# A change to a kernel

A Trainium2 kernel in raw Bass. Each change is traced through the code before it is run; then its result is given, and at the end why.

## The inputs

From the reference program:

~~~python
kernel_name = 'mk_hybrid_d4_jaxref_r8_b51f23'
~~~

The reference program's inputs, by name, type and shape:

~~~text
L0_attn_a_x: float32 [4, 1024, 128]
L0_attn_a_rms_w: float32 [128]
L0_attn_a_in_W: float32 [128, 512]
L0_attn_a_in_b: float32 [512]
L0_attn_a_conv_w: float32 [256, 4]
L0_attn_a_conv_b: float32 [256]
L0_attn_a_A_log: float32 [256, 16]
L0_attn_a_dbc_W: float32 [256, 48]
L0_attn_a_dbc_b: float32 [48]
L0_attn_a_dup_W: float32 [16, 256]
L0_attn_a_dup_b: float32 [256]
L0_attn_a_out_W: float32 [256, 128]
L0_attn_a_out_b: float32 [128]
L0_attn_b_W_attn: float32 [128, 384]
L0_attn_b_W_proj: float32 [128, 128]
L0_ffn_w_up: float32 [512, 128]
L0_ffn_w_down: float32 [128, 512]
L1_attn_a_wq: float32 [128, 128]
L1_attn_a_bq: float32 [128]
L1_attn_a_wk: float32 [128, 128]
L1_attn_a_bk: float32 [128]
L1_attn_a_wv: float32 [128, 128]
L1_attn_a_bv: float32 [128]
L1_attn_a_wo: float32 [128, 128]
L1_attn_a_bo: float32 [128]
L1_attn_b_Wq: float32 [128, 128]
L1_attn_b_bq: float32 [128]
L1_attn_b_Wk: float32 [128, 128]
L1_attn_b_bk: float32 [128]
L1_attn_b_Wv: float32 [128, 128]
L1_attn_b_bv: float32 [128]
L1_attn_b_Wo: float32 [128, 128]
L1_attn_b_bo: float32 [128]
L1_ffn_router_w: float32 [8, 128]
L1_ffn_expert_fc: float32 [8, 128, 512]
L1_ffn_expert_proj: float32 [8, 128, 512]
L2_attn_a_attn_W: float32 [128, 384]
L2_attn_a_attn_b: float32 [384]
L2_attn_a_out_W: float32 [128, 128]
L2_attn_a_out_b: float32 [128]
L2_attn_b_in_proj_w: float32 [800, 128]
L2_attn_b_conv_w: float32 [512, 4]
L2_attn_b_conv_b: float32 [512]
L2_attn_b_dt_bias: float32 [32]
L2_attn_b_A_log: float32 [32]
L2_attn_b_ln_w: float32 [256]
L2_attn_b_out_proj_w: float32 [128, 256]
L2_ffn_W1: float32 [512, 128]
L2_ffn_b1: float32 [512]
L2_ffn_W2: float32 [128, 512]
L2_ffn_b2: float32 [128]
L3_attn_a_Win: float32 [128, 128]
L3_attn_a_b_in: float32 [128]
L3_attn_a_Wg: float32 [128, 128]
L3_attn_a_bg: float32 [128]
L3_attn_a_Wout: float32 [128, 128]
L3_attn_a_bout: float32 [128]
L3_attn_a_convw: float32 [128, 3]
L3_attn_a_convb: float32 [128]
L3_attn_a_A: float32 [128, 16]
L3_attn_a_Wb: float32 [128, 16]
L3_attn_a_bb: float32 [16]
L3_attn_a_Wc: float32 [128, 16]
L3_attn_a_bc: float32 [16]
L3_attn_a_Wdt: float32 [128, 128]
L3_attn_a_bdt: float32 [128]
L3_attn_b_Wq: float32 [128, 64]
L3_attn_b_Wk: float32 [128, 16]
L3_attn_b_Wv: float32 [128, 32]
L3_attn_b_Wp: float32 [128, 128]
L3_attn_b_bp: float32 [128]
L3_ffn_w1_w: float32 [512, 128]
L3_ffn_w1_s: float32 [512]
L3_ffn_w2_w: float32 [512, 128]
L3_ffn_w2_s: float32 [512]
L3_ffn_h1_w: float32 [512, 512]
L3_ffn_h1_s: float32 [512]
L3_ffn_h2_w: float32 [512, 512]
L3_ffn_h2_s: float32 [512]
L3_ffn_w3_w: float32 [128, 512]
L3_ffn_w3_s: float32 [128]
~~~

## The kernel

This version passes the check below. Parts that the changes do not touch are left out, as marked.

~~~python
from contextlib import ExitStack, contextmanager
import numpy as np
import concourse.bass as bass
from concourse import mybir
ALU = mybir.AluOpType
ACT = mybir.ActivationFunctionType
AX = mybir.AxisListType
F32 = mybir.dt.float32
BF16 = mybir.dt.bfloat16
ds = bass.ds
LAYERS = list(range(16))
P = 128
B, S, D = 4, 1024, 128
T = B * S
NT = 512
TILES = T // NT
# ... lines 17 to 21 left out
def stage(nc, tag):
    with ExitStack() as ctx:
        sems = []
        def sb(name, shape, dt=F32):
            return ctx.enter_context(nc.sbuf_tensor(f"{tag}_{name}", shape, dt))
        def ps(name, shape):
            return ctx.enter_context(nc.psum_tensor(f"{tag}_ps_{name}", shape, F32))
        def sem(name):
            s = nc.alloc_semaphore(f"{tag}_{name}")
            sems.append(s)
            return s
# ... lines 33 to 35 left out
class Net:
    def __init__(self, nc, ctx, dram):
        self.nc, self.dram = nc, dram
        sb = lambda n, s, d=F32: ctx.enter_context(nc.sbuf_tensor(n, s, d))
        self.x = sb("x_res", [P, T])
        self.xn = sb("x_norm", [P, T])
        self.ident = sb("ident", [P, P])
        self.center = sb("center", [P, P])
        self.ones = sb("ones_over_1", [P, P])
        self.mean = sb("ones_over_d", [P, P])
        self.identb = sb("ident_bf16", [P, P], BF16)
        self.cols = sb("const_cols", [P, 8])
        self.ln_eps = self.cols[:, 0:1]
        self.rms_eps = self.cols[:, 1:2]
        self.one = self.cols[:, 2:3]
        self.zero = self.cols[:, 3:4]
        self.rms_floor = self.cols[:, 4:5]
def load_consts(net):
    nc = net.nc
    with stage(nc, "init") as (sb, ps, sem):
        loaded, made = sem("loaded"), sem("made")
        with nc.Block() as block:
            @block.sync
            def _(sp):
                sp.dma_start(net.x[:, :], net.dram["x"]).then_inc(loaded, 16)
                sp.dma_start(net.ident[:, :], net.dram["ident"]).then_inc(loaded, 16)
                sp.wait_ge(loaded, 32)
            @block.vector
            def _(dve):
                for j, v in enumerate((LN_EPS, RMS_EPS, 1.0, 0.0, RMS_FLOOR)):
                    nc.vector.memset(net.cols[:, j:j + 1], v)
                nc.vector.memset(net.ones[:, :], 1.0)
                nc.vector.memset(net.mean[:, :], 1.0 / D)
                dve.wait_ge(loaded, 32)
                nc.vector.tensor_scalar(net.center[:, :], net.ident[:, :], -1.0 / D, None, ALU.add)
                nc.vector.tensor_copy(net.identb[:, :], net.ident[:, :])
def store_out(net, out):
    nc = net.nc
    with stage(nc, "fin") as (sb, ps, sem):
        stored = sem("stored")
        with nc.Block() as block:
            @block.sync
            def _(sp):
                sp.dma_start(out, net.x[:, :]).then_inc(stored, 16)
                sp.wait_ge(stored, 16)
# ... lines 81 to 162 stand in the diff
    NW = P * FC * P
    with stage(nc, tag) as (sb, ps, sem):
        if rms_in:
            fac = sb("rms_factor", [P, T])
            layer_norm(net, tag + "_ln", ("div", RMS_FLOOR, fac))
        else:
            layer_norm(net, tag + "_ln")
        w = [sb("w_up", [P, FC * P]), sb("w_down", [P, FC * P])]
        wt = [sb("q_up", [P, FC * P]), sb("q_down", [P, FC * P])]
        neg = sb("below", [P, FC * P])
        absum = sb("abs_sum", [P, 2])
        thr = sb("threshold", [P, 4])
        bias = sb("biases", [P, 8])
        g = sb("hidden", [P, 2, FC, NT])
        gsq = sb("hidden_sq", [P, FC, NT])
        ssum = sb("sum_sq", [P, NT])
        y = sb("down", [P, T])
        msq = sb("mean_sq", [P, T]) if rms_in else None
        pw = ps("weight_sum", [P, NT])
        ph = ps("up", [P, 2, 2, NT])
        py = ps("down_acc", [P, 2, NT])
        pm = ps("ms_acc", [P, NT])
        w_in, abs_ready, wsum_ready, w_ready, chain = (sem(n) for n in (
            "weights_in", "abs_ready", "wsum_ready", "w_ready", "chain"))
        x_ready, up_ready, gelu_done, g_free = (sem(n) for n in (
            "x_ready", "up_ready", "gelu_done", "g_free"))
        ss_ready, dn_ready, dn_free, tail_a, tail_b = (sem(n) for n in (
            "ss_ready", "dn_ready", "dn_free", "tail_act", "tail_dve"))
        with nc.Block() as block:
            @block.sync
            def _(sp):
                sp.dma_start(w[0][:, :], net.dram[wup]).then_inc(w_in, 16)
                sp.dma_start(w[1][:, :].rearrange("p (k d) -> p k d", k=FC),
                             net.dram[wdn].rearrange("(k p) d -> p k d", p=P)).then_inc(w_in, 16)
                if b1:
                    sp.dma_start(bias[:, 0:4], net.dram[b1]).then_inc(w_in, 16)
                    sp.dma_start(bias[:, 4:5], net.dram[b2]).then_inc(w_in, 16)
            def down(pe, i, p):
                pe.wait_ge(gelu_done, 4 * i + 2 * p + 4)
                pe.wait_ge(dn_free, 2 * i + p + 1)
                for k in range(FC):
# ... lines 204 to 210 left out
            def _(pe):
# ... lines 212 to 214 left out
                with pe.Fori(0, TILES // 2) as i:
                    for p in range(2):
                        if rms_in:
                            pe.wait_ge(x_ready, 2 * i + p + 1)
                        for half in range(2):
                            pe.wait_ge(gelu_done, 4 * i + 2 * p + half + 1)
                            for c in range(2):
                                k = 2 * half + c
                                mm = nc.tensor.matmul(ph[:, half, c, :], wt[0][:, k * P:(k + 1) * P],
                                                      xn[:, ds((2 * i + p) * NT, NT)], start=True, stop=True)
# ... lines 225 to 229 left out
            def _(act):
                act.sem_inc(gelu_done, 2)
                with act.Fori(0, TILES // 2) as i:
                    for p in range(2):
                        act.wait_ge(g_free, 2 * i + p + 1)
                        for half in range(2):
                            act.wait_ge(up_ready, 4 * i + 2 * p + half + 1)
                            if b1:
                                for c in range(2):
                                    k = 2 * half + c
                                    a = nc.scalar.activation(g[:, p, k, :], ph[:, half, c, :],
                                                             ACT.Gelu, bias=bias[:, k:k + 1])
# ... lines 242 to 244 left out
                if rms_in:
                    nc.scalar.preload_act_table_set("natural_log_exp_and_others")
                    steps = ((ACT.Ln, {}), (ACT.Exp, dict(scale=0.5)), (ACT.Ln, dict(bias=net.rms_floor)),
                             (ACT.Exp, dict(scale=-1.0)))
                    for k, (func, more) in enumerate(steps):
                        for q in range(4):
                            if k == 0:
                                act.wait_ge(x_ready, TILES + 4 * (q + 1))
# ... lines 253 to 257 left out
            def _(dve):
                dve.wait_ge(w_in, 64 if b1 else 32)
                for m in range(2):
                    last = nc.vector.tensor_reduce(absum[:, m:m + 1], w[m][:, :], AX.X, ALU.add,
                                                   apply_absolute_value=True)
                last.then_inc(abs_ready, 1)
# ... lines 264 to 271 left out
                for m in range(2):
# ... lines 273 to 282 left out
                    nc.vector.tensor_tensor(wt[m][:, :], w[m][:, :], wt[m][:, :], ALU.add).then_inc(chain, 1)
# ... lines 284 to 288 left out
                if rms_in:
                    with dve.Fori(0, TILES) as i:
                        tok = ds(i * NT, NT)
                        nc.vector.tensor_tensor(xn[:, tok], xn[:, tok], fac[:, tok], ALU.mult).then_inc(x_ready, 1)
                with dve.Fori(0, TILES // 2) as i:
                    for p in range(2):
                        tok = ds((2 * i + p) * NT, NT)
                        if rms_in:
# ... lines 297 to 300 left out
                            nc.vector.tensor_tensor(gsq[:, 0:2, :], gsq[:, 0:2, :], gsq[:, 2:4, :], ALU.add).then_inc(chain, 1)
                            dve.wait_ge(chain, c0 + 2)
                            nc.vector.tensor_tensor(ssum[:, :], gsq[:, 0, :], gsq[:, 1, :], ALU.add).then_inc(chain, 1)
# ... lines 304 to 309 left out
                            dve.wait_ge(x_ready, TILES + (2 * i + p) * 2 + 2)
                        else:
                            dve.wait_ge(dn_ready, 2 * i + p + 1)
                            nc.vector.scalar_tensor_tensor(x[:, tok], py[:, p, :], bias[:, 4:5], x[:, tok],
                                                           ALU.add, ALU.add).then_inc(x_ready, 1)
# ... lines 315 to 317 left out
                if rms_in:
# ... lines 319 to 322 left out
                    for q in range(4):
                        part = slice(q * 2 * NT, (q + 1) * 2 * NT)
                        dve.wait_ge(tail_b, q + 1)
                        nc.vector.tensor_tensor(x[:, part], x[:, part], y[:, part], ALU.add)
HEADS = 16
# ... lines 328 to 330 left out
AHEAD = 24
TURN_COST = 1200
DECAY_SPAN = 384
def attention(net, tag, w, dq, scale, rope=False, alibi=False, decay=False, bias=False, out_bias=False):
    nc, x, xn, dram = net.nc, net.x, net.xn, net.dram
    R = HEADS * dq
# ... lines 337 to 343 left out
    with ExitStack() as ctx:
# ... lines 345 to 347 left out
        attn_project(net, tag, w, dq, rope, bias, decay, parts, v, qs, ks)
        attn_core(net, tag, w, dq, r0, scale, alibi, decay, parts, v, qs, ks, heads_out, sums)
    attn_output(net, tag, w, out_bias, heads_out, sums, rsums)
def attn_project(net, tag, w, dq, rope, bias, decay, parts, v, qs, ks):
    nc, xn, dram = net.nc, net.xn, net.dram
    R = HEADS * dq
    with stage(nc, tag + "_proj") as (sb, ps, sem):
# ... lines 355 to 368 left out
        with nc.Block() as block:
            @block.sync
            def _(sp):
                for j, n in enumerate(("wq", "wk", "wq_sw", "wk_sw")[:NW]):
                    sp.dma_start(ws[j][:, :], dram[w[n]]).then_inc(w_in, 16)
                    n_in[0] += 16
                    if bias:
                        sp.dma_start(bcol[0:R, j:j + 1], dram[w["b" + n[1:]]]).then_inc(w_in, 16)
# ... lines 377 to 379 left out
                if bias:
# ... lines 381 to 385 left out
                for b in range(B):
# ... lines 387 to 389 left out
                    for j, n in enumerate("qk"):
                        for slot in range(6):
                            sp.dma_start(parts[n].rearrange("(b h s d) t -> b s h d t", b=B, s=6, d=dq)[b, slot],
                                         part[0:R, j, PAIRS[slot][j], b * S:(b + 1) * S]).then_inc(stored, 16)
                sp.wait_ge(stored, 16 * 12 * B)
            @block.tensor
            def _(pe):
                pe.wait_ge(w_in, n_in[0])
                with pe.Fori(0, TILES) as i:
                    for j in range(2):
                        pe.wait_ge(mm_free, 2 * i + j + 1)
                        for m in range(j, NW, 2):
                            mm = nc.tensor.matmul(pq[:, m, :], ws[m][:, :], xn[:, ds(i * NT, NT)],
                                                  start=True, stop=True)
                        mm.then_inc(mm_ready, 1)
                for m in range(T // P):
                    if m % 4 == 0 and m >= 8:
                        pe.wait_ge(v_free, m // 4 - 1)
                    mm = nc.tensor.matmul(pv[:, m // 4 % 2, m % 4 * P:(m % 4 + 1) * P],
                                          xn[:, m * P:(m + 1) * P], wv[:, :], start=True, stop=True)
# ... lines 410 to 412 left out
            def _(dve):
# ... lines 414 to 418 left out
                with dve.Fori(0, B) as b:
                    for h in range(2):
                        for j in range(2):
# ... lines 422 to 424 left out
                            if rope:
                                nc.vector.scalar_tensor_tensor(t1[0:R, j, h, :], pq[0:R, j, :], bcol[0:R, j:j + 1],
                                                               tab[0:R, 0, h * NT:(h + 1) * NT], ALU.add, ALU.mult)
                                nc.vector.scalar_tensor_tensor(t2[0:R, j, h, :], pq[0:R, 2 + j, :], bcol[0:R, 2 + j:3 + j],
                                                               tab[0:R, 1, h * NT:(h + 1) * NT], ALU.add, ALU.mult
                                                               ).then_inc(made, 1)
                                dve.wait_ge(made, n + 1)
                                nc.vector.tensor_tensor(t1[0:R, j, h, :], t1[0:R, j, h, :], t2[0:R, j, h, :],
                                                        ALU.add).then_inc(val, 1)
                            elif bias:
                                nc.vector.tensor_scalar(t1[0:R, j, h, :], pq[0:R, j, :], bcol[0:R, j:j + 1], None,
                                                        ALU.add).then_inc(val, 1)
                            else:
                                nc.vector.tensor_copy(t1[0:R, j, h, :], pq[0:R, j, :]).then_inc(val, 1)
                            dve.wait_ge(val, n + 1)
                            dve.sem_inc(mm_free, 1)
                for m in range(T // P // 4):
                    dve.wait_ge(v_ready, m + 1)
                    for c in range(4):
# ... lines 444 to 446 left out
                        if bias:
                            a = nc.vector.tensor_tensor(dst, src, bv[:, :].rearrange("p (g h e) -> p g h e", g=4, e=8),
                                                        ALU.add)
# ... lines 450 to 453 left out
            def _(act):
                def first(b, m):
                    h, j = m // 2, m % 2
                    act.wait_ge(val, 4 * b + m + 1)
                    nc.scalar.activation(part[0:R, j, 0, ds(b * S + h * NT, NT)], t1[0:R, j, h, :],
                                         ACT.Copy).then_inc(hi, 1)
                def second(b, m):
                    h, j = m // 2, m % 2
                    act.wait_ge(rest, 4 * b + m + 1)
                    nc.scalar.activation(part[0:R, j, 1, ds(b * S + h * NT, NT)], t1[0:R, j, h, :],
# ... lines 464 to 471 left out
            def _(pool):
# ... lines 473 to 475 left out
                def remain(b, m):
                    h, j = m // 2, m % 2
                    pool.wait_ge(hi, 4 * b + m + 1)
                    nc.gpsimd.tensor_tensor(t1[0:R, j, h, :], t1[0:R, j, h, :], part[0:R, j, 0, ds(b * S + h * NT, NT)],
                                            ALU.subtract).then_inc(rest, 1)
                def third(b, m):
# ... lines 482 to 484 left out
                    nc.gpsimd.tensor_tensor(part[0:R, j, 2, tok], t1[0:R, j, h, :], part[0:R, j, 1, tok],
# ... lines 486 to 496 left out
def attn_core(net, tag, w, dq, r0, scale, alibi, decay, parts, v, qs, ks, heads_out, sums):
# ... lines 498 to 501 left out
    with stage(nc, tag + "_core") as (sb, ps, sem):
# ... lines 503 to 533 left out
        with nc.Block() as block:
# ... lines 535 to 595 left out
            def p2_scores(pe, n, u, kt, j):
                pe.wait_ge(b_free, 32 * n + 4 * kt + j + 1)
                for c in range(2):
                    a0, a1 = max(c * NT, kt * P), (c + 1) * NT
                    if a0 >= a1:
                        continue
# ... lines 602 to 635 left out
            def _(pe):
# ... lines 637 to 645 left out
                def one(n, u, i, left=2):
                    steps = iter([(1, k) for k in range(AHEAD, P1)] + [(1, P1)] + [(2, k) for k in range(AHEAD)])
                    at, spent, passed = next(steps), 0, 0
                    pe.wait_ge(m_in, 48 * n + 96)
                    for kt in range(KT):
                        for j in range(4):
                            p2_scores(pe, n, u, kt, j)
                            passed += P2_COST(kt)
                            while at and spent <= passed * P1_ALL / P2_ALL:
# ... lines 655 to 662 left out
                                at = next(steps, None)
# ... lines 664 to 673 left out
            def _(act):
                nc.scalar.preload_act_table_set("natural_log_exp_and_others")
                act.sem_inc(b_free, 2)
                def one(n):
                    for kt in range(KT):
                        for j in range(4):
# ... lines 680 to 682 left out
                            nc.scalar.activation(pt[:, kt % 2, j, kt * P:S], pb[j % 2][:, kt * P:S], ACT.Exp,
                                                 scale=scale).then_inc(b_free, 1)
# ... lines 685 to 757 left out
def attn_output(net, tag, w, out_bias, heads_out, sums, rsums):
    nc, x, dram = net.nc, net.x, net.dram
    with stage(nc, tag + "_out") as (sb, ps, sem):
# ... lines 761 to 764 left out
        py = ps("proj", [P, 2, NT])
# ... lines 766 to 768 left out
        with nc.Block() as block:
# ... lines 770 to 786 left out
            def _(dve):
# ... lines 788 to 791 left out
                def add(t):
                    tok = slice(t * NT, (t + 1) * NT)
                    dve.wait_ge(y_ready, t + 1)
                    if out_bias:
                        nc.vector.scalar_tensor_tensor(x[:, tok], py[:, t % 2, :], bo[:, 0:1], x[:, tok],
                                                       ALU.add, ALU.add).then_inc(y_free, 1)
                    else:
                        nc.vector.tensor_tensor(x[:, tok], py[:, t % 2, :], x[:, tok], ALU.add).then_inc(y_free, 1)
                for t in range(TILES):
# ... lines 801 to 805 left out
                    if t:
                        if t == 1:
                            dve.wait_ge(w_in, 32 if out_bias else 16)
                        add(t - 1)
                add(TILES - 1)
            @block.tensor
            def _(pe):
                pe.wait_ge(w_in, 32 if out_bias else 16)
                for t in range(TILES):
# ... lines 815 to 821 left out
def experts_ffn(net, tag, w):
    nc, x, xn, dram = net.nc, net.x, net.xn, net.dram
    NTOK = T // P
    layer_norm(net, tag + "_ln")
    with stage(nc, tag) as (sb, ps, sem):
# ... lines 827 to 832 left out
        with stage(nc, tag + "_route") as (sb2, ps2, sem2):
# ... lines 834 to 839 left out
            with nc.Block() as block:
# ... lines 841 to 847 left out
                def _(pe):
                    pe.wait_ge(routed, 16)
                    for m in range(NTOK):
                        mm = nc.tensor.matmul(pl[:, m, :], xn[:, m * P:(m + 1) * P], rw[:, :], start=True, stop=True)
# ... lines 852 to 861 left out
                def _(dve):
# ... lines 863 to 876 left out
                    for m in range(TILES):
# ... lines 878 to 884 left out
        py = ps("down", [P, NT])
        bc_ready, xm_ready, up_ready, relu_done, sq_done, dn_done, y_free = (sem(n) for n in (
            "mask", "masked", "up", "relu", "square", "down", "y_free"))
        E = EXPERTS
        with nc.Block() as block:
            @block.tensor
            def _(pe):
# ... lines 892 to 916 left out
                with pe.Fori(0, TILES) as i:
# ... lines 918 to 927 left out
            def _(act):
                act.sem_inc(relu_done, 2)
                with act.Fori(0, TILES) as i:
# ... lines 931 to 937 left out
            def _(dve):
# ... lines 939 to 942 left out
                def masked(i, e):
                    n = E * i + e
                    dve.wait_ge(bc_ready, n + 1)
                    nc.vector.tensor_tensor(xm[:, e % 2, :], pb[:, e % 2, :], xn[:, ds(i * NT, NT)],
                                            ALU.mult).then_inc(xm_ready, 1)
                with dve.Fori(0, TILES) as i:
# ... lines 949 to 961 left out
                    nc.vector.tensor_tensor(x[:, tok], py[:, :], x[:, tok], ALU.add).then_inc(y_free, 1)
def gated_ffn(net, tag):
    nc, x, xn, dram = net.nc, net.x, net.xn, net.dram
    layer_norm(net, tag + "_ln")
    with stage(nc, tag) as (sb, ps, sem):
# ... lines 967 to 972 left out
        with stage(nc, tag + "_gate") as (sb2, ps2, sem2):
# ... lines 974 to 976 left out
            with nc.Block() as block:
# ... lines 978 to 985 left out
                def _(pe):
                    pe.wait_ge(loaded, 96)
                    with pe.Fori(0, TILES) as i:
                        for k in range(HC):
                            pe.wait_ge(done, HC * i + k + 1)
                            for m in range(2):
                                mm = nc.tensor.matmul(pg[:, k % 2, m, :], w12[m][:, k * P:(k + 1) * P],
                                                      xn[:, ds(i * NT, NT)], start=True, stop=True)
                            mm.then_inc(ready, 1)
                @block.scalar
                def _(act):
                    act.wait_ge(loaded, 96)
                    nc.scalar.preload_act_table_set("silu_and_others")
                    with act.Fori(0, TILES) as i:
                        for k in range(HC):
                            act.wait_ge(ready, HC * i + k + 1)
                            act.wait_ge(done, HC * i + k + 1)
                            nc.scalar.activation(sg[:, k % 2, :], pg[:, k % 2, 0, :], ACT.Silu,
                                                 scale=sc[:, k:k + 1]).then_inc(silu, 1)
                @block.vector
                def _(dve):
                    dve.sem_inc(done, 2)
                    with dve.Fori(0, TILES) as i:
# ... lines 1009 to 1015 left out
        py = ps("out", [P, 2, NT])
        h_ready, h_done, y_ready, y_free = (sem(n) for n in ("hidden", "gelu", "y", "y_free"))
        with nc.Block() as block:
            @block.tensor
            def _(pe):
# ... lines 1021 to 1031 left out
                with pe.Fori(0, TILES // 2) as i:
# ... lines 1033 to 1043 left out
            def _(act):
                act.sem_inc(h_done, 4)
                with act.Fori(0, TILES // 2) as i:
                    for m in range(2):
                        for p in range(2):
                            for k in range(HC):
# ... lines 1050 to 1053 left out
                                nc.scalar.activation(g[m][:, p, k, :], ph[:, k, :], ACT.Gelu,
                                                     scale=sc[:, 8 + 4 * m + k:9 + 4 * m + k]).then_inc(h_done, 1)
            @block.vector
            def _(dve):
                dve.sem_inc(y_free, 2)
                dve.sem_inc(y_ready, 2)
                with dve.Fori(0, TILES // 2) as i:
                    for p in range(2):
                        tok = ds((2 * i + p) * NT, NT)
                        dve.wait_ge(y_ready, 2 * i + p + 3)
                        nc.vector.scalar_tensor_tensor(x[:, tok], py[:, p, :], sc[:, 16:17], x[:, tok],
                                                       ALU.mult, ALU.add).then_inc(y_free, 1)
NS = 16
def selective_ssm(net, tag, w, H, taps, left, rms, low_rank, a_is_log, residual):
    nc, x, xn, dram = net.nc, net.x, net.xn, net.dram
    PADDED = S + taps - 1
    with stage(nc, tag) as (sb, ps, sem):
# ... lines 1071 to 1081 left out
        with ExitStack() as fctx:
            fac = fctx.enter_context(nc.sbuf_tensor(f"{tag}_rms_factor", [P, T], F32)) if rms else None
            layer_norm(net, tag + "_ln", ("rsqrt", RMS_EPS, fac) if rms else None)
            ssm_input(net, tag, w, H, taps, left, rms, fac, gate, xs, cols, bin_, cvb, rmsw, cvw, acol, w_dbc, w_dt,
# ... lines 1086 to 1091 left out
def ssm_input(net, tag, w, H, taps, left, rms, fac, gate, xs, cols, bin_, cvb, rmsw, cvw, acol, w_dbc, w_dt, w_out,
              spread, loaded, PADDED):
    nc, x, xn, dram = net.nc, net.x, net.xn, net.dram
    with stage(nc, tag + "_in") as (sb, ps, sem):
# ... lines 1096 to 1103 left out
        with nc.Block() as block:
# ... lines 1105 to 1112 left out
            def _(pe):
                pe.wait_ge(loaded, 112)
                with pe.Fori(0, TILES // 2) as i:
                    for p in range(2):
                        tok = ds((2 * i + p) * NT, NT)
                        if rms:
                            pe.wait_ge(h_ready, 2 * i + p + 1)
                        for m in range(M):
                            n = (2 * i + p) * M + m
                            pe.wait_ge(p_free, n + 1)
                            nc.tensor.matmul(pp[:, (p * M + m) % 4, :], win[:, m * P:(m + 1) * P],
                                             hh[:, p, :] if rms else xn[:, tok], start=True, stop=True
                                             ).then_inc(p_ready, 1)
            @block.scalar
            def _(act):
# ... lines 1128 to 1131 left out
                with act.Fori(0, B) as b:
                    for p in range(2):
                        tok = ds((2 * b + p) * NT, NT)
                        for m in range(M):
                            act.wait_ge(p_ready, (2 * b + p) * M + m + 1)
                            src = pp[:, (p * M + m) % 4, :]
                            if m < H:
                                dst = xp[:, m, ds(b, 1), left + p * NT:left + (p + 1) * NT].rearrange("p o t -> p (o t)")
                                nc.scalar.activation(dst, src, ACT.Identity, bias=bin_[:, m:m + 1]).then_inc(p_free, 1)
                            else:
                                nc.scalar.activation(gate[:, m - H, tok], src, ACT.Silu,
                                                     bias=bin_[:, m:m + 1]).then_inc(p_free, 1)
# ... lines 1144 to 1148 left out
            def _(dve):
# ... lines 1150 to 1156 left out
                if rms:
                    with dve.Fori(0, TILES // 2) as i:
                        for p in range(2):
                            tok = ds((2 * i + p) * NT, NT)
                            dve.wait_ge(p_free, (2 * i + p) * M + 1)
                            nc.vector.scalar_tensor_tensor(hh[:, p, :], xn[:, tok], rmsw[:, 0:1], fac[:, tok],
                                                           ALU.mult, ALU.mult).then_inc(h_ready, 1)
                with dve.Fori(0, B) as b:
                    for h in range(H):
                        dve.wait_ge(p_free, 4 + (2 * b + 2) * M)
                        dve.wait_ge(xs_done, H * b + h + 1)
                        for k in range(taps):
                            src = xp[:, h, ds(b, 1), k:k + S].rearrange("p o t -> p (o t)")
                            last = k == taps - 1
                            dst = cv[:, 1 if last else 0, h, :]
                            if k == 0:
                                a = nc.vector.tensor_scalar(dst, src, cvw[:, h, 0:1], cvb[:, h:h + 1], ALU.mult, ALU.add)
                            else:
                                dve.wait_ge(chain, (H * b + h) * (taps - 1) + k + 1)
                                a = nc.vector.scalar_tensor_tensor(dst, src, cvw[:, h, k:k + 1], cv[:, 0, h, :],
                                                                   ALU.mult, ALU.add)
                            a.then_inc(conv if last else chain, 1)
def ssm_delta(net, tag, H, low_rank, a_is_log, xs, delta, bcp, dtb, dbb, acol, w_dbc, w_dt):
    nc = net.nc
    with stage(nc, tag + "_dt") as (sb, ps, sem):
# ... lines 1182 to 1191 left out
        with nc.Block() as block:
# ... lines 1193 to 1196 left out
            def _(pe):
                with pe.Fori(0, TILES // 2) as i:
# ... lines 1199 to 1213 left out
            def _(act):
                nc.scalar.preload_act_table_set("natural_log_exp_and_others")
                C = [0]
                if a_is_log:
                    nc.scalar.activation(acol[:, :, :], acol[:, :, :], ACT.Exp).then_inc(a_chain, 1)
                    C[0] = 1
                with act.Fori(0, TILES // 2) as i:
                    for p in range(2):
                        act.wait_ge(d_chain, 2 * (2 * i + p) + 1)
                        for h in range(H):
# ... lines 1224 to 1226 left out
                            nc.scalar.activation(ab[:, p, h, 1, :], ab[:, p, h, 0, :], ACT.Exp,
                                                 scale=-1.0).then_inc(a_chain, 1)
                            act.wait_ge(a_chain, 2 * q + C[0] + 2)
                            a = nc.scalar.activation(ab[:, p, h, 2, :], ab[:, p, h, 1, :], ACT.Ln, bias=net.one)
                        a.then_inc(l_done, 1)
            @block.vector
            def _(dve):
# ... lines 1234 to 1238 left out
                with dve.Fori(0, TILES // 2) as i:
                    for p in range(2):
# ... lines 1241 to 1243 left out
                        nc.vector.tensor_scalar(z[:, p, :], pz[:, p, :], dbb[:, 0:1], None, ALU.add).then_inc(z_done, 1)
# ... lines 1245 to 1255 left out
                    for p in range(2):
# ... lines 1257 to 1259 left out
                        for h in range(H):
                            a = nc.vector.tensor_scalar(mx[:, p, h, :], pd[:, p, h, :], dtb[:, h:h + 1], None,
                                                        ALU.add)
                        a.then_inc(d_chain, 1)
                        dve.wait_ge(l_done, t + 1)
                        nc.vector.scalar_tensor_tensor(delta[:, :, tok], mx[:, p, :, :], 0.0, ab[:, p, :, 2, :],
                                                       ALU.max, ALU.add).then_inc(d_chain, 1)
# ... lines 1267 to 1269 left out
def ssm_scan(net, tag, H, xs, delta, bcp, acol, spread):
    nc = net.nc
    R, RS = 2, 4
    NC = 3 - H
    with stage(nc, tag + "_scan") as (sb, ps, sem):
# ... lines 1275 to 1284 left out
        with nc.Block() as block:
# ... lines 1286 to 1324 left out
            def _(act):
# ... lines 1326 to 1332 left out
                with act.Fori(0, B) as b:
                    copy_b(b, 0)
                    for n in range(NS):
# ... lines 1336 to 1338 left out
                        for h in range(H):
# ... lines 1340 to 1342 left out
                            nc.scalar.activation(decay[:, (n * H + h) % R, :], delta[:, h, ds(b * S, S)], ACT.Exp,
                                                 scale=acol[:, h, n:n + 1]).then_inc(a_done, 1)
# ... lines 1345 to 1358 left out
            def _(dve):
                dve.sem_inc(scanned, R)
                dve.sem_inc(hc_done, RS)
                dve.sem_inc(y_done, R)
                dve.sem_inc(y_out, 1)
                def scan(q, m):
# ... lines 1365 to 1367 left out
                    nc.vector.tensor_tensor_scan(hs[:, m % RS, :], decay[:, m % R, :], bx[:, m % R, :], 0.0, ALU.mult,
                                                 ALU.add).then_inc(scanned, 1)
                def times_c(b, m):
# ... lines 1371 to 1374 left out
                    dve.wait_ge(scanned, q + 1 + R)
                    nc.vector.tensor_tensor(hc[:, m % R, :], hs[:, m % RS, :], pc[:, n % NC, :], ALU.mult).then_inc(hc_done, 1)
                with dve.Fori(0, B) as b:
# ... lines 1378 to 1382 left out
                    dve.wait_ge(y_done, H * NS * (b + 1) + R)
                    nc.vector.tensor_copy(xs[:, :, ds(b * S, S)], acc[:, :, :]).then_inc(y_out, 1)
def ssm_output(net, tag, H, y, gate, w_out, bout, residual):
    nc, x, xn = net.nc, net.x, net.xn
    with stage(nc, tag + "_out") as (sb, ps, sem):
        py = ps("proj", [P, 2, NT])
        gated, ready, free, added = sem("gated"), sem("ready"), sem("free"), sem("added")
        with nc.Block() as block:
# ... lines 1391 to 1406 left out
            def _(dve):
                if residual:
                    nc.vector.tensor_tensor(x[:, :], x[:, :], xn[:, :], ALU.add).then_inc(added, 1)
                    dve.wait_ge(added, 1)
                dve.sem_inc(free, 2)
                with dve.Fori(0, TILES // 2) as i:
                    for p in range(2):
                        tok = ds((2 * i + p) * NT, NT)
                        dve.wait_ge(ready, 2 * i + p + 1)
                        nc.vector.scalar_tensor_tensor(x[:, tok], py[:, p, :], bout[:, 0:1], x[:, tok],
                                                       ALU.add, ALU.add).then_inc(free, 1)
SSD_HEADS, SSD_P = 32, 8
UNITS = T // P
CPS = S // P
def ssd(net, tag):
    nc, x, xn, dram = net.nc, net.x, net.xn, net.dram
# ... lines 1423 to 1438 left out
def ssd_input(net, tag, xbc, zs, dt, w_out, PADDED, taps, DI):
    nc, xn, dram = net.nc, net.xn, net.dram
    with stage(nc, tag + "_in") as (sb, ps, sem):
# ... lines 1442 to 1451 left out
        with nc.Block() as block:
# ... lines 1453 to 1492 left out
            def _(dve):
# ... lines 1494 to 1497 left out
                for u in range(UNITS):
                    dve.wait_ge(z_silu, u + 1)
                    nc.vector.tensor_tensor(dt[:, u, :], pz[:, u % 2, DI:DI + SSD_HEADS], dtb[:, :],
                                            ALU.add).then_inc(z_free, 1)
                with dve.Fori(0, B) as b:
                    for m in range(4):
                        dve.wait_ge(p_free, 4 + 8 * b + 8)
                        dve.wait_ge(xs_done, 4 * b + m + 1)
                        for k in range(taps):
                            src = xbc[:, m, ds(b, 1), k:k + S].rearrange("p o t -> p (o t)")
                            last = k == taps - 1
# ... lines 1509 to 1516 left out
                            a.then_inc(conv if last else chain, 1)
# ... lines 1518 to 1523 left out
def ssd_steps(net, tag, dt, e_cs, e_out, e_all, csp):
# ... lines 1525 to 1527 left out
    with stage(nc, tag + "_dt") as (sb, ps, sem):
        tri = sb("triangle", [P, P])
        last = sb("last_row", [P, P])
# ... lines 1531 to 1539 left out
        with nc.Block() as block:
            @block.sync
            def _(sp):
                sp.dma_start(tri[:, :], dram["triangle"]).then_inc(loaded, 16)
                sp.dma_start(last[:, :], dram["last_row"]).then_inc(loaded, 16)
                sp.dma_start(arow[:, 0, :], dram["d2_alog"].to_broadcast((P, SSD_HEADS))).then_inc(loaded, 16)
            @block.scalar
            def _(act):
# ... lines 1548 to 1551 left out
                nc.scalar.activation(t2[:, :], t1[:, :], ACT.Exp, scale=-1.0).then_inc(c, 1)
                act.wait_ge(c, 2)
                nc.scalar.activation(t3[:, :], t2[:, :], ACT.Ln, bias=net.one).then_inc(c, 1)
                nc.scalar.activation(arow[:, :, :], arow[:, :, :], ACT.Exp).then_inc(c, 1)
                act.wait_ge(c, 8)
                nc.scalar.activation(flat(e_cs), flat(cs), ACT.Exp).then_inc(c, 1)
                nc.scalar.activation(flat(e_all), t2[:, :], ACT.Exp).then_inc(c, 1)
                nc.scalar.activation(flat(e_out), t3[:, :], ACT.Exp).then_inc(c, 1)
            @block.vector
            def _(dve):
                nc.vector.memset(csp[96:P, :], 0.0)
                dve.wait_ge(c, 4)
                nc.vector.scalar_tensor_tensor(flat(dt), flat(dt), 0.0, t3[:, :], ALU.max, ALU.add).then_inc(c, 1)
# ... lines 1565 to 1612 left out
def ssd_chunks(net, tag, xbc, dt, e_cs, e_out, e_all, csp, DI):
# ... lines 1614 to 1617 left out
    with stage(nc, tag + "_chunks") as (sb, ps, sem):
# ... lines 1619 to 1632 left out
        py, po, pst = ps("y_diag", [P, NT]), ps("y_off", [P, NT]), ps("state", [P, NT])
# ... lines 1634 to 1637 left out
        with nc.Block() as block:
# ... lines 1639 to 1715 left out
            def _(act):
                nc.scalar.preload_act_table_set("natural_log_exp_and_others")
                act.sem_inc(l_done, 2)
                def one(u, b, c, p, more):
                    for g in range(NG):
                        act.wait_ge(l_ready, NG * u + g + 1)
                        act.wait_ge(m_done, NG * u + g + 1)
                        nc.scalar.activation(dec[:, g % 2, :, :], pl[g % 2][:, :, :], ACT.Exp).then_inc(l_done, 1)
                units(act, one)
            @block.vector
            def _(dve):
# ... lines 1727 to 1741 left out
                def one(u, b, c, p, more):
# ... lines 1743 to 1757 left out
                    nc.vector.tensor_tensor(state[:, :, :], pst[:, 0:DI].rearrange("p (h e) -> p h e", e=SSD_P),
                                            state[:, :, :], ALU.add).then_inc(s_done, 1)
# ... lines 1760 to 1770 left out
def ssd_output(net, tag, xbc, zs, w_out, DI):
    nc, x = net.nc, net.x
    with stage(nc, tag + "_out") as (sb, ps, sem):
        sq = sb("squares", [P, CPS, DI])
# ... lines 1775 to 1777 left out
        py = ps("turned", [P, 2, 2, NT])
# ... lines 1779 to 1781 left out
        with nc.Block() as block:
            @block.vector
            def _(dve):
                n = [0]
                def step(a):
                    a.then_inc(c, 1)
                    n[0] += 1
                    dve.wait_ge(c, n[0])
# ... lines 1790 to 1806 left out
                def add(t):
                    dve.wait_ge(ready, t + 1)
                    nc.vector.tensor_tensor(x[:, t * NT:(t + 1) * NT], po[:, t % 2, :], x[:, t * NT:(t + 1) * NT],
                                            ALU.add).then_inc(done, 1)
# ... lines 1811 to 1817 left out
            def _(act):
                nc.scalar.preload_act_table_set("natural_log_exp_and_others")
                def root(b):
                    act.wait_ge(c, 9 * b + 5)
                    nc.scalar.activation(st[:, 3, :, :], st[:, 2, :, :], ACT.Ln, bias=net.ln_eps,
                                         scale=1.0 / DI).then_inc(c, 1)
                    act.wait_ge(c, 9 * b + 6)
                    nc.scalar.activation(st[:, 4, :, :], st[:, 3, :, :], ACT.Exp, scale=-0.5).then_inc(c, 1)
# ... lines 1826 to 1857 left out
        net = Net(nc, ctx, dram)
# ... lines 1859 to 1960 left out
def ssm_layouts(i):
# ... lines 1962 to 1984 left out
    out = {
        "s0_win": g("in_W"), "s0_a": g("A_log").reshape(2, P, NS).transpose(1, 0, 2),
        "s0_cols": cols(2, 4, bin=g("in_b"), cvb=g("conv_b"), dtb=g("dup_b"), dbb=triple(b[16:], b[:16]),
                        rms=g("rms_w"), bout=g("out_b"), cvw=g("conv_w")),
# ... lines 1989 to 2031 left out
~~~

## The check

Each version is built for the chip and then run in the instruction-level simulator with its race detector on. The run must end, and the outputs must be finite and agree with the reference within bounds. A version can fail by a data race, a semaphore race, a deadlock, NaN or inf, wrong values, a read of memory that it has not written, or a refusal by the build. The simulator fills memory that was never written with NaN and refuses most reads of bytes that still belong to an earlier tile. The race detector takes semaphore waits and drains, with what follows from them, as order. Queue order serves between TensorE's matmuls and transposes, except in the row-tile case below; on another engine it does not order a compute instruction's write after an earlier compute instruction's read, whatever the distance. It also counts as data races, when nothing orders them, two engines on one PSUM bank and 32-partition quadrant, reads included; two matmuls from different row tiles of one tiling mode into one bank and quadrant; and two Pool instructions in which different Q7 cores both read or both write the same 16 partitions, the cores being counted from each operand's start partition. A wait on an engine's compute instruction covers its earlier compute instructions. Most reads of SBUF or PSUM bytes last written under another tensor's name are refused, padding included.

## Change 1, to the kernel above

~~~diff
--- before.py
+++ after.py
@@ -81,82 +81,93 @@
 def layer_norm(net, tag, rms=None):
     nc = net.nc
     x, xn = net.x, net.xn
+    R = 4
     with stage(nc, tag) as (sb, ps, sem):
-        cen = ps("centered", [P, 2, NT])
-        var = ps("var", [P, 2, NT])
-        sq = sb("squares", [P, 2, NT])
-        lnv = sb("log_var", [P, 2, NT])
-        rstd = sb("rstd", [P, 2, NT])
-        ms = sb("mean_square", [P, 2, NT]) if rms else None
-        lms = sb("log_ms", [P, 2, NT]) if rms else None
-        root = sb("root", [P, 2, NT]) if rms else None
+        cen = ps("centered", [P, R, NT])
+        var = ps("var", [P, R, NT])
+        sq = sb("squares", [P, R, NT])
+        lnv = sb("log_var", [P, R, NT])
+        rstd = sb("rstd", [P, R, NT])
+        ms = sb("mean_square", [P, R, NT]) if rms else None
+        root = sb("root", [P, R, NT]) if rms else None
         cen_free = sem("centered_free")
         cen_ready, sq_ready, var_ready = sem("centered"), sem("squares"), sem("var")
         ln_ready, rstd_ready = sem("log_var"), sem("rstd")
-        ms_ready, lms_ready, rt_ready, f_ready = sem("ms"), sem("lms"), sem("root"), sem("factor")
-        f2_ready = sem("log_root")
+        xn_ready, ms_ready, log_ready, root_ready, logr_ready, fac_ready = (sem(n) for n in (
+            "xn", "ms", "log_ms", "root", "log_root", "factor"))
         with nc.Block() as block:
             @block.tensor
             def _(pe):
-                with pe.Fori(0, TILES // 2) as i:
-                    for p in range(2):
-                        pe.wait_ge(cen_free, 2 * i + p + 1)
-                        nc.tensor.matmul(cen[:, p, :], net.center[:, :], x[:, ds((2 * i + p) * NT, NT)],
+                for t in range(TILES + 2):
+                    if t < TILES:
+                        if t >= R:
+                            pe.wait_ge(cen_free, t - R + 1)
+                        nc.tensor.matmul(cen[:, t % R, :], net.center[:, :], x[:, t * NT:(t + 1) * NT],
                                          start=True, stop=True).then_inc(cen_ready, 1)
-                    for p in range(2):
-                        pe.wait_ge(sq_ready, 2 * i + p + 1)
-                        nc.tensor.matmul(var[:, p, :], net.mean[:, :], sq[:, p, :],
+                    if t >= 2:
+                        pe.wait_ge(sq_ready, t - 1)
+                        nc.tensor.matmul(var[:, (t - 2) % R, :], net.mean[:, :], sq[:, (t - 2) % R, :],
                                          start=True, stop=True).then_inc(var_ready, 1)
             @block.scalar
             def _(act):
                 nc.scalar.preload_act_table_set("natural_log_exp_and_others")
-                with act.Fori(0, TILES // 2) as i:
-                    for p in range(2):
-                        act.wait_ge(cen_ready, 2 * i + p + 1)
-                        nc.scalar.activation(sq[:, p, :], cen[:, p, :], ACT.Square).then_inc(sq_ready, 1)
-                    for p in range(2):
-                        act.wait_ge(var_ready, 2 * i + p + 1)
-                        nc.scalar.activation(lnv[:, p, :], var[:, p, :], ACT.Ln,
-                                             bias=net.ln_eps).then_inc(ln_ready, 1)
-                        act.wait_ge(ln_ready, 2 * i + p + 1)
-                        nc.scalar.activation(rstd[:, p, :], lnv[:, p, :], ACT.Exp,
-                                             scale=-0.5).then_inc(rstd_ready, 1)
-                        if rms:
-                            act.wait_ge(ms_ready, 2 * i + p + 1)
-                            nc.scalar.activation(lms[:, p, :], ms[:, p, :], ACT.Ln).then_inc(lms_ready, 1)
-                            act.wait_ge(lms_ready, 2 * i + p + 1)
-                            fac = rms[2][:, ds((2 * i + p) * NT, NT)]
-                            if rms[0] == "div":
-                                nc.scalar.activation(root[:, p, :], lms[:, p, :], ACT.Exp, scale=0.5).then_inc(rt_ready, 1)
-                                act.wait_ge(rt_ready, 2 * i + p + 1)
-                                nc.scalar.activation(root[:, p, :], root[:, p, :], ACT.Ln,
-                                                     bias=net.rms_floor).then_inc(f2_ready, 1)
-                                act.wait_ge(f2_ready, 2 * i + p + 1)
-                                nc.scalar.activation(fac, root[:, p, :], ACT.Exp, scale=-1.0)
-                            else:
-                                nc.scalar.activation(fac, lms[:, p, :], ACT.Exp, scale=-0.5)
+                def square(t):
+                    act.wait_ge(cen_ready, t + 1)
+                    nc.scalar.activation(sq[:, t % R, :], cen[:, t % R, :], ACT.Square).then_inc(sq_ready, 1)
+                def log_var(t):
+                    act.wait_ge(var_ready, t + 1)
+                    if t >= R:
+                        act.wait_ge(rstd_ready, t - R + 1)
+                    nc.scalar.activation(lnv[:, t % R, :], var[:, t % R, :], ACT.Ln, bias=net.ln_eps).then_inc(ln_ready, 1)
+                def inverse_root(t):
+                    act.wait_ge(ln_ready, t + 1)
+                    if t >= R:
+                        act.wait_ge(ms_ready if rms else xn_ready, t - R + 1)
+                    nc.scalar.activation(rstd[:, t % R, :], lnv[:, t % R, :], ACT.Exp, scale=-0.5).then_inc(rstd_ready, 1)
+                def log_ms(t):
+                    act.wait_ge(ms_ready, t + 1)
+                    if t >= R:
+                        act.wait_ge(fac_ready, t - R + 1)
+                    nc.scalar.activation(root[:, t % R, :], ms[:, t % R, :], ACT.Ln).then_inc(log_ready, 1)
+                def root_ms(t):
+                    act.wait_ge(log_ready, t + 1)
+                    nc.scalar.activation(root[:, t % R, :], root[:, t % R, :], ACT.Exp, scale=0.5).then_inc(root_ready, 1)
+                def log_root(t):
+                    act.wait_ge(root_ready, t + 1)
+                    nc.scalar.activation(root[:, t % R, :], root[:, t % R, :], ACT.Ln,
+                                         bias=net.rms_floor).then_inc(logr_ready, 1)
+                def factor(t):
+                    act.wait_ge(logr_ready if rms[0] == "div" else log_ready, t + 1)
+                    nc.scalar.activation(rms[2][:, t * NT:(t + 1) * NT], root[:, t % R, :], ACT.Exp,
+                                         scale=-1.0 if rms[0] == "div" else -0.5).then_inc(fac_ready, 1)
+                steps = [(0, square), (2, log_var), (3, inverse_root)]
+                if rms:
+                    steps += [(5, log_ms), (6, root_ms), (7, log_root), (8, factor)] if rms[0] == "div" else [
+                        (5, log_ms), (6, factor)]
+                for t in range(TILES + steps[-1][0]):
+                    for lag, step in steps:
+                        if 0 <= t - lag < TILES:
+                            step(t - lag)
             @block.vector
             def _(dve):
-                dve.sem_inc(cen_free, 2)
-                with dve.Fori(0, TILES // 2) as i:
-                    for p in range(2):
-                        tok = ds((2 * i + p) * NT, NT)
-                        dve.wait_ge(rstd_ready, 2 * i + p + 1)
-                        last = nc.vector.tensor_tensor(xn[:, tok], cen[:, p, :], rstd[:, p, :], ALU.mult)
-                        if rms:
-                            last.then_inc(f_ready, 1)
-                            nc.vector.tensor_tensor(ms[:, p, :], var[:, p, :], rstd[:, p, :],
-                                                    ALU.mult).then_inc(f_ready, 1)
-                            dve.wait_ge(f_ready, 4 * i + 2 * p + 2)
-                            nc.vector.tensor_tensor(ms[:, p, :], ms[:, p, :], rstd[:, p, :],
-                                                    ALU.mult).then_inc(cen_free, 1)
-                            dve.wait_ge(cen_free, 2 * i + p + 3)
-                            nc.vector.tensor_scalar(ms[:, p, :], ms[:, p, :],
-                                                    1e-19 if rms[0] == "div" else rms[1], None,
-                                                    ALU.max if rms[0] == "div" else ALU.add
-                                                    ).then_inc(ms_ready, 1)
-                        else:
-                            last.then_inc(cen_free, 1)
+                for t in range(TILES):
+                    dve.wait_ge(rstd_ready, t + 1)
+                    a = nc.vector.tensor_tensor(xn[:, t * NT:(t + 1) * NT], cen[:, t % R, :], rstd[:, t % R, :], ALU.mult)
+                    if not rms:
+                        a.then_inc(xn_ready, 1)
+                        dve.wait_ge(xn_ready, t + 1)
+                        dve.sem_inc(cen_free, 1)
+                        continue
+                    if t >= R:
+                        dve.wait_ge(log_ready, t - R + 1)
+                    nc.vector.tensor_tensor(ms[:, t % R, :], var[:, t % R, :], rstd[:, t % R, :],
+                                            ALU.mult).then_inc(cen_free, 1)
+                    dve.wait_ge(cen_free, t + 1)
+                    nc.vector.tensor_tensor(ms[:, t % R, :], ms[:, t % R, :], rstd[:, t % R, :],
+                                            ALU.mult).then_inc(xn_ready, 1)
+                    dve.wait_ge(xn_ready, t + 1)
+                    nc.vector.tensor_scalar(ms[:, t % R, :], ms[:, t % R, :], 1e-19 if rms[0] == "div" else rms[1], None,
+                                            ALU.max if rms[0] == "div" else ALU.add).then_inc(ms_ready, 1)
 def ternary_ffn(net, tag, wup, wdn, rms_in, floor, b1=None, b2=None):
     nc, x, xn = net.nc, net.x, net.xn
     FC = 4
~~~

### Trace

1. The hunk, in order:
   - `R = 4`. `cen` and `var` become [P,4,512] fp32 in PSUM, and `sq`, `lnv`, `rstd` (with `ms`, `root` under rms) become [P,4,512] in SBUF. `lms` goes.
   - Semaphores: `lms_ready`, `rt_ready`, `f_ready`, `f2_ready` go. `xn_ready`, `log_ready`, `root_ready`, `logr_ready`, `fac_ready` come, and `ms_ready` stays.
   - TensorE: unrolled, cen(t) then var(t-2), for t = 0..9.
   - ScalarE: lagged steps square 0, log_var 2, inverse_root 3. Under "div" also log_ms 5, root_ms 6, log_root 7, factor 8; otherwise log_ms 5, factor 6.
   - VectorE: unrolled. The seed `dve.sem_inc(cen_free, 2)` goes, and the in-place `ms` chain has new counters.

2. PSUM space. One tile slice is 512 fp32 = 2 KiB, exactly one bank. `cen` takes 4 banks and `var` takes 4, so 8 × 2 KiB = 16 KiB, all of PSUM. Does a caller hold PSUM at that time? `ternary_ffn` calls `layer_norm` before its `ps(...)` lines, and `experts_ffn` and `gated_ffn` call it before their stage. `selective_ssm` calls it inside its stage, with lines 1071 to 1081 left out. The attention and ssd calls are also left out. The printed callers leave all 8 banks free.

3. SBUF space. Non-rms scratch goes from 12 to 24 KiB and rms scratch from 24 to 40 KiB. Ternary rms: x and xn 32, constants about 2.3, fac 16, scratch 40, about 90 KiB. For the ssm, the later input stage holds padded rows and `cv` beside `fac`; `cv` is [P,2,2,S], 16 KiB, and padded xp is about 32 KiB at H=2, so that stage already needs more than 40 KiB in the same place. The growth is not near the limit of about 208 KiB as far as a total can be formed.

4. `cen` slots. PE at t=0..3 writes fresh banks with no wait. At t=4 it runs `pe.wait_ge(cen_free, t - R + 1)`, which is 1.
   - Non-rms: `cen_free` reaches 1 only after `dve.wait_ge(xn_ready, 1)`, so xn(0) has read bank 0.
   - Rms: the increment sits on the first ms product, issued after xn(0), and a wait on it covers the earlier one.
   - ScalarE's square(0) also read bank 0. xn(0) waited `rstd_ready` 1, and inverse_root(0) comes after square(0) on ScalarE.
   - Last: t=7 waits 4, so tiles 0..3 are released. Closed.

5. `var` slots. At t=6 PE writes var(4) into slot 0, whose readers were log_var(0) and, under rms, the product of tile 0. The same iteration's cen(6) waited `cen_free` 3, covering both. At t=8 and t=9 there is no cen wait. Is var(6) in slot 2 and var(7) in slot 3 safe? The t=7 wait for 4 proved the products of tiles 0..3 done, so tiles 2 and 3 are released. In the non-rms form that wait covers xn(3), hence rstd(3) and log_var(3). Closed.

6. Bank collisions. For one tile, square reads cen before sq_ready, and VectorE reads cen only after rstd. log_var reads var before VectorE's product does, again through `rstd_ready`. PE writes the same bank only after step 4 or 5's wait. Other concurrent accesses are to other tiles modulo 4, hence other banks. No pair of engines meets unordered in a bank.

7. `sq` slots. square(4) overwrites slot 0, last read by var(0). It has no explicit slot wait, only `act.wait_ge(cen_ready, 5)`. PE issued var(0) at t=2 and cen(4) at t=4. The Trainium skill's TensorE page says matmuls start and complete in program order, so cen(4)'s increment covers var(0). Additionally, cen(4) waited `cen_free` 1, which itself follows var(0). For square(7), var(3) was issued at t=5, before cen(7). Closed.

8. `lnv` and `rstd` slots on ScalarE, where queue order does not protect a write after a read.
   - log_var(4): `act.wait_ge(rstd_ready, 1)` proves inverse_root(0) finished reading lnv slot 0. log_var(7) waits 4.
   - inverse_root(4), non-rms: waits `xn_ready` 1, so xn(0) has finished reading rstd slot 0.
   - inverse_root(4), rms: waits `ms_ready` 1, which is the tensor_scalar after both products that read rstd(0). Covered.
   - The reads have waits of their own: `ln_ready` t+1 for lnv and `rstd_ready` t+1 on VectorE.

9. `ms` chain. At t=4 VectorE waits `log_ready` 1 before overwriting slot 0; log_ms(0) is its only ScalarE reader. Product one increments `cen_free` to t+1 and is waited; product two increments `xn_ready` to t+1 and is waited; the scalar step increments `ms_ready`. Could `cen_free` reach t+1 by another increment? It has one increment per tile, from VectorE only, and the seed of 2 is gone together with the old `+ 3` in the wait. Rms and non-rms branches never mix in one call, so `xn_ready` has one producer per call too. No ambiguity.

10. `root` chain, merged with the old `lms`. log_ms(4) waits `ms_ready` 5 and `fac_ready` 1, so factor(0) has finished reading root slot 0. root_ms waits `log_ready`, log_root waits `root_ready`, factor waits `logr_ready` (div) or `log_ready`. Every in-place write thus has its predecessor's completion. Each `fac` slice is written once. Arithmetic for div is exp(-ln(exp(0.5 ln ms) + floor)) and for rsqrt is exp(-0.5 ln ms), both as before.

11. Deadlock. Take div, the longest.
   - PE cen(7) needs the tile 3 product, needing inverse_root(3) in ScalarE trip 6. That trip needs cen(6) and var(4), both from PE t=6. Available.
   - VectorE tile 4 needs log_ms(0), ScalarE trip 5. That trip needs cen(5), hence product 1, plus var(3), rstd(2) and ms(0). None needs tile 4.
   - Trip 7 inverse_root(4) needs ms(0).
   - Trip 9 log_ms(4) needs ms(4) (rstd(4) from trip 7, log_ready 1 from trip 5) and factor(0) from trip 8.
   - Trip 12 log_ms(7) needs ms(7), hence rstd(7) from trip 10 and log_ms(3) from trip 8, and factor(3) from trip 11.
   Loop ends: `range(8 + 8)` reaches t=15, factor(7); rsqrt `range(14)` reaches 13, factor(7); non-rms `range(11)` reaches 10, inverse_root(7). PE's last var is tile 7 at t=9. No cycle.

12. Operand legality. Each VectorE op has at most one PSUM input (`cen` or `var`), and outputs are fp32 in SBUF. Matmul outputs are 512 columns in one bank, with start=True. ScalarE functions are the same as before. First reads: lnv, rstd, ms and root are all written under their own names before being read.

13. Exit. The last `fac_ready` and `cen_free` increments have no waiter. The old non-rms `cen_free` tail and the old final `fac` writes were also closed only by the block's end, which the later readers already rested on. Lines 33 to 35, which handle stage exit, are left out; the change adds only one semaphore net.

14. Weighing. No fault found in ordering, counters, progress or values. The riskiest new access is square(t) overwriting `sq[:, t % R, :]` without its own free wait; `act.wait_ge(cen_ready, t + 1)` closes it, since var(t-4) precedes cen(t) on TensorE. The remaining doubt is PSUM filled to all 8 banks under callers whose lines are left out. The forecast is a pass.

Verdict before the run: it passes the check (chance of passing: 91 in 100).

### Result

The version passed the check.

## Why change 1 passed

A near version deadlocked:

~~~text
DeadlockException: Deadlock detected!
simulate(): machine quiescent with 63 timeline(s) still parked — deadlock:
  core 0 I-105: parked on SemWait { wait: SyncWait { sync_type: semaphore, id: 101, ant_name: Some("l0_ln_centered_free"), wait_mode: sem_ge_imm, wait_value: Some(1), wait_reg: None }, receive_overhead_ns: 29 }
  core 0 I-138: parked on SemWait { wait: SyncWait { sync_type: semaphore, id: 102, ant_name: Some("l0_ln_centered"), wait_mode: sem_ge_imm, wait_value: Some(5), wait_reg: None }, receive_overhead_ns: 8 }
[cut]
~~~

From that version to this one:

~~~diff
--- before.py
+++ after.py
@@ -141,8 +141,8 @@
                     nc.scalar.activation(rms[2][:, t * NT:(t + 1) * NT], root[:, t % R, :], ACT.Exp,
                                          scale=-1.0 if rms[0] == "div" else -0.5).then_inc(fac_ready, 1)
-                steps = [(0, square), (3, log_var), (4, inverse_root)]
+                steps = [(0, square), (2, log_var), (3, inverse_root)]
                 if rms:
-                    steps += [(6, log_ms), (7, root_ms), (8, log_root), (9, factor)] if rms[0] == "div" else [
-                        (6, log_ms), (7, factor)]
+                    steps += [(5, log_ms), (6, root_ms), (7, log_root), (8, factor)] if rms[0] == "div" else [
+                        (5, log_ms), (6, factor)]
                 for t in range(TILES + steps[-1][0]):
                     for lag, step in steps:
~~~

The ring depth and the ScalarE lags must fit each other. TensorE's cen(4) stands behind `pe.wait_ge(cen_free, t - R + 1)`, value 1. VectorE gives that only after `dve.wait_ge(rstd_ready, t + 1)` for tile 0, so inverse_root(0) must come before square(4) in ScalarE's program. With `steps = [(0, square), (2, log_var), (3, inverse_root)]` it runs in trip 3, and trip 4 then opens with square(4), waiting `cen_ready` 5. The same gap holds at the end: inverse_root(3) is in trip 6 and square(7) in trip 7.

With `(4, inverse_root)`, inverse_root(0) moves to trip 4, behind square(4) in the same trip. Square(4) needs cen(4), cen(4) needs `cen_free` 1, and that needs inverse_root(0), which is queued behind square(4): a cycle. The message fits it. I-105 waits on `l0_ln_centered_free` for 1, and I-138 on `l0_ln_centered` for 5, likely cen(4) and square(4), since it names no engine.

The rule comes from the code: with R = 4 and square first in a trip, inverse_root's lag must be under 4. The rms lags shifted with it; the cycle already closes in the three common steps. ScalarE is strict FIFO by the Trainium skill's PSUM page, so the cycle would also hang a chip (not run).

The trace in hindsight. The forecast was right. Step 11 decided it: it tied cen(7) to inverse_root(3) in trip 6, one trip before square(7). It never showed the first such meeting, square(4) in trip 4 against inverse_root(0) in trip 3, which is where the near version stopped.

One false detail in step 11: trip 5 "needs cen(5), hence product 1, plus var(3), rstd(2) and ms(0)". Trip 5 makes rstd(2); inverse_root(2) there waits `ln_ready` 3. The conclusion stands.

Step 13 is false for the rms form where it says that the last `cen_free` increment has no waiter: VectorE itself runs `dve.wait_ge(cen_free, t + 1)`, which is 8 at t=7. It holds for the non-rms form and for `fac_ready`, and nothing else rests on it.

Step 14 named the `sq` overwrite as riskiest, while the tightest place was this lag. Steps 2, 3 and 13 leaned on left-out lines; the pass settles the doubts on PSUM and SBUF space and on the stage exit in the simulator.

To carry over. When a loop over a ring of R slots is unrolled into lagged steps on an in-order engine, write out trip R: the step that leads to a slot's release must stand before the step that waits for the slot's refill.
